# A change to a kernel

A Trainium2 kernel in raw Bass. Each change is traced through the code before it is run; then its result is given, and at the end why.

## The inputs

From the reference program:

~~~python
kernel_name = 'mk_recurrent_d1_jaxref_r4_e008f3'
_drawn_inputs = setup_inputs
def setup_inputs(seed: int=0):
    np.random.seed(seed)
    _w = jnp.asarray
    def _L0_attn_setup():
        import jax, jax.numpy as jnp
        import numpy as np
        D_MODEL = 256
        N_STATE = 256
        def _ssm_scan(A, B_x):
            a = jnp.broadcast_to(A, B_x.shape)
            def combine(c1, c2):
                a1, b1 = c1
                a2, b2 = c2
                return (a1 * a2, a2 * b1 + b2)
            _, h = jax.lax.associative_scan(combine, (a, B_x), axis=1)
            return h
        key = jax.random.key(seed)
        k_x, k_A, k_Bw, k_Bb, k_Cw, k_Cb = jax.random.split(key, 6)
        x = jax.random.normal(k_x, (8, 512, D_MODEL), dtype=jnp.float32)
        log_A = jax.random.normal(k_A, (N_STATE,), dtype=jnp.float32) * 0.1 - 1.0
        bnd_B = 1.0 / np.sqrt(D_MODEL)
        B_w = jax.random.uniform(k_Bw, (N_STATE, D_MODEL), minval=-bnd_B, maxval=bnd_B, dtype=jnp.float32)
        B_b = jax.random.uniform(k_Bb, (N_STATE,), minval=-bnd_B, maxval=bnd_B, dtype=jnp.float32)
        bnd_C = 1.0 / np.sqrt(N_STATE)
        C_w = jax.random.uniform(k_Cw, (D_MODEL, N_STATE), minval=-bnd_C, maxval=bnd_C, dtype=jnp.float32)
        C_b = jax.random.uniform(k_Cb, (D_MODEL,), minval=-bnd_C, maxval=bnd_C, dtype=jnp.float32)
        return {'x': x, 'log_A': log_A, 'B_w': B_w, 'B_b': B_b, 'C_w': C_w, 'C_b': C_b}
    _L0_attn_in = _L0_attn_setup()
    def _L0_ffn_setup():
        import jax, jax.numpy as jnp
        import numpy as np
        B, S, H, I, E, TOP_K = (1, 512, 256, 512, 8, 2)
        key = jax.random.key(seed)
        ks = jax.random.split(key, 6)
        x = jax.random.normal(ks[0], (B, S, H), dtype=jnp.float32)
        Wr = jax.random.normal(ks[1], (H, E), dtype=jnp.float32) * (1.0 / np.sqrt(H))
        br = jnp.zeros((E,), dtype=jnp.float32)
        W1 = jax.random.normal(ks[2], (E, H, I), dtype=jnp.float32) * (1.0 / np.sqrt(H))
        W3 = jax.random.normal(ks[3], (E, H, I), dtype=jnp.float32) * (1.0 / np.sqrt(H))
        W2 = jax.random.normal(ks[4], (E, I, H), dtype=jnp.float32) * (1.0 / np.sqrt(I))
        return {'x': x, 'Wr': Wr, 'br': br, 'W1': W1, 'W3': W3, 'W2': W2}
    _L0_ffn_in = _L0_ffn_setup()
    _d = {'L0_attn_x': _L0_attn_in['x'], 'L0_attn_log_A': _L0_attn_in['log_A'], 'L0_attn_B_w': _L0_attn_in['B_w'], 'L0_attn_B_b': _L0_attn_in['B_b'], 'L0_attn_C_w': _L0_attn_in['C_w'], 'L0_attn_C_b': _L0_attn_in['C_b'], 'L0_ffn_Wr': _L0_ffn_in['Wr'], 'L0_ffn_br': _L0_ffn_in['br'], 'L0_ffn_W1': _L0_ffn_in['W1'], 'L0_ffn_W3': _L0_ffn_in['W3'], 'L0_ffn_W2': _L0_ffn_in['W2']}
    _x0 = _d['L0_attn_x']
    _d['L0_attn_x'] = jax.random.normal(jax.random.fold_in(jax.random.key(seed), 1), (8, 1024, 256), dtype=_x0.dtype)
    del _x0
    return _d
def setup_inputs(seed=0):
    import zlib
    import numpy as np
    out = dict(_drawn_inputs(seed))
    spreads = {'L0_ffn_br': (0.0, 0.293)}
    factors = {'L0_attn_log_A': 64.0, 'L0_attn_B_b': 8.0, 'L0_attn_C_b': 6.491}
    for name, (base, spread) in spreads.items():
        noise = np.random.default_rng([zlib.crc32(name.encode()), seed]).standard_normal(out[name].shape)
        drawn = base * np.exp(spread * noise) if base else spread * noise
        out[name] = jnp.asarray(drawn.astype(out[name].dtype))
    for name, factor in factors.items():
        out[name] = (out[name] * factor).astype(out[name].dtype)
    return out
~~~

## The kernel

This version passes the check below. Parts that the changes do not touch are left out, as marked.

~~~python
from contextlib import ExitStack, contextmanager
import concourse.bass as bass
from concourse import mybir
P = 128
BATCH, SEQ, D = 8, 1024, 256
E, I = 8, 512
N_STATE = 256
EPS = 1e-5
T = BATCH * SEQ
TILES = T // P
CT = 4
CHUNKS = TILES // CT
CW = CT * P
KD = D // P
ROW = D + 2
KI = I // P
KN = N_STATE // P
TW = 2 * P
PAIR_TILES = 2 * T // TW
# ... lines 20 to 26 left out
W_COLS = 2 * KD * I + KI * D
W3_AT, W2_AT = KD * I, 2 * KD * I
W_PARTS = ((0, KD * I), (W3_AT, KD * I), (W2_AT, KI * D))
LO_AT = W2_AT
# ... lines 31 to 53 left out
def loop(eng, start, end, step):
    with eng.Fori(0, (end - start) // step) as n:
        yield n * step + start
def build(nc, x, log_A, B_w, B_b, C_w, C_b, Wr, br, W1, W3, W2, out):
    f32, f32r, bf16, i32 = mybir.dt.float32, mybir.dt.float32r, mybir.dt.bfloat16, mybir.dt.int32
    ALU, ACT, AX = mybir.AluOpType, mybir.ActivationFunctionType, mybir.AxisListType
    x_v = x.rearrange("b (j p) d -> p (b j) d", p=P)
    out_v = out.rearrange("b (j p) d -> p (b j) d", p=P)
    xn_rows = nc.dram_tensor("xn_rows", [T + TW, ROW], f32).ap()
    xn_v = xn_rows[0:T, 0:D].rearrange("(j p) d -> p j d", p=P)
    weights_v = xn_rows[0:T, D:ROW].rearrange("(j p) k -> p j k", p=P)
    y_rows = nc.dram_tensor("y_rows", [T + TW, D], f32).ap()
    y_v = y_rows[0:T, :].rearrange("(j p) d -> p j d", p=P)
    ctx = ExitStack()
    with ctx:
        def sb(name, shape, dt, where=ctx):
            return where.enter_context(nc.sbuf_tensor(name, shape, dt))
        def sem(name):
            return ctx.enter_context(nc.semaphore(name))
        x_kept = sb("x_kept", [P, LOADED_AGAIN[0] * CT, D], f32)
        h_sb = sb("h_sb", [P, BATCH * KN * SEQ], f32)
        ident = sb("ident", [P, P], f32)
        token_idx = sb("token_idx", [P, SLOT_TILES], i32)
        choice_of = sb("choice_of", [P, SLOT_TILES], f32)
        plan = sb("plan", [P, PLAN], i32)
        token_at = sb("token_at", [P, SLOT_TILES], i32)
        weights = sb("weights", [P, TILES, 2], f32)
        A_sb = sb("A_sb", [P, KN], f32)
        Bb_sb = sb("Bb_sb", [P, KN], f32)
        late_x = ExitStack()
        x_late = sb("x_late", [P, len(LOADED_AGAIN) * CT, D], f32, late_x)
        with ExitStack() as head:
            xnT = sb("xnT", [P, CHUNKS, KD, CW], f32, head)
            scratch = sb("scratch", [P, 2 * CT * D], f32, head)
            BwT = sb("BwT", [P, KD, N_STATE], f32, head)
            Wr_sb = sb("Wr_sb", [P, KD, E], f32, head)
            Wr_q = sb("Wr_q", [P, KD, Q], f32, head)
            stats = sb("stats", [P, 4, CT, 6], f32, head)
            meanvar = sb("meanvar", [P, CHUNKS, CT, 2], f32, head)
            rstd = sb("rstd", [P, CHUNKS, CT], f32, head)
            shift = sb("shift", [P, CHUNKS, CT], f32, head)
            br_sb = sb("br_sb", [P, E], f32, head)
            eps_sb = sb("eps_sb", [P, 1], f32, head)
            zero_bf = sb("zero_bf", [P, 2 * SLOT_TILES], bf16, head)
        with ExitStack() as mid:
# ... lines 99 to 113 stand in the diff
            Cb_raw = sb("Cb_raw", [P, D], f32, tail)
            Cw_raw = sb("Cw_raw", [P, KD, N_STATE], f32, tail)
            CwT = sb("CwT", [P, KN * D], f32, tail)
            pad_to_weights = sb("pad_to_weights", [P, W_COLS - 2 * KN * D - 3 * D - P], f32, tail)
            yy = sb("yy", [P, CHUNKS, CT * D], f32, tail)
        late_x.close()
        with ExitStack() as odd:
            odd_raw = sb("odd_raw", [P, W_COLS], f32, odd)
            odd_W = sb("odd_W", [P, 2 * W_COLS], f32r, odd)
            odd_xh = sb("odd_xh", [P, KD * P], f32r, odd)
            odd_xl = sb("odd_xl", [P, KD * P], f32r, odd)
            odd_h = sb("odd_h", [P, I], f32, odd)
            odd_hh = sb("odd_hh", [P, I], f32r, odd)
            odd_hl = sb("odd_hl", [P, I], f32r, odd)
            odd_y = sb("odd_y", [P, D], f32, odd)
            odd_y_low = sb("odd_y_low", [P, D], f32, odd)
            odd_xg = sb("odd_xg", [P, ROW], f32, odd)
        with ExitStack() as planning:
            odd_weights = sb("odd_weights", [P, 3 * W_COLS], f32, planning)
            plan_work = sb("plan_work", [P, 2 * KD * P + 3 * I], f32, planning)
        del pad_to_weights, odd_weights
        def x_of(c):
# ... lines 136 to 142 stand in the diff
            plan_cursor[0] += cols
            assert plan_cursor[0] <= plan_work.shape[1]
            return plan_work[:, at:at + cols]
        def xn_of(c):
            home = c - SECOND_USE + FIRST_USE if c >= SECOND_USE else c
            return h_sb[:, home * CT * D:(home + 1) * CT * D].rearrange("p (t d) -> p t d", t=CT)
        def wait_home(eng, c):
            if c == SECOND_USE:
                eng.wait_ge(xn_stored[FIRST_USE // 2], 32)
                eng.wait_ge(xnT_psum, FIRST_USE + CHUNKS - SECOND_USE)
        def wait_xn(eng, c):
            eng.wait_ge(xn_dve_ready, DVE_DONE[c])
            eng.wait_ge(xn_pool_ready, POOL_DONE[c])
            eng.wait_ge(xn_act_ready, ACT_DONE[c])
        zeros = xnT[:, 2, 0, 0:ROW]
        tab = [scratch[:, n * 512:(n + 1) * 512] for n in range(4)]
        cursor = [(BATCH - 1) * KN * SEQ]
        def late(cols, dt=f32):
            at = cursor[0]
            cursor[0] += cols
            assert cursor[0] <= BATCH * KN * SEQ
            v = h_sb[:, at:at + cols]
            return v if dt == f32 else v.bitcast(dt)
        Bw_raw = xnT[:, CHUNKS - 1, 0, :].rearrange("p (k d) -> p k d", k=KN)
        root, newton = xnT[:, CHUNKS - 1, 1, 0:TILES], xnT[:, CHUNKS - 1, 1, TILES:3 * TILES]
        before = late(P)
        ones = late(P)
        before_bf, ones_bf = late(P // 2, bf16), late(P // 2, bf16)
        iota_two = late(SLOT_TILES, bf16)
        iota_f = late(SLOT_TILES)
        token_val, edge_step = late(1), late(1)
        rank_desc = late(E)
        ENDS = PAIRS + 4
        slot_ends = tab[3][:, 2 * SLOT_TILES:2 * SLOT_TILES + ENDS]
        slot_ends_lo, slot_ends_hi = late(ENDS // 2, bf16), late(ENDS // 2, bf16)
        slot, edge = slot_ends[:, 0:PAIRS], slot_ends[:, PAIRS:ENDS]
        slot_lo, edge_lo = slot_ends_lo[:, 0:PAIRS], slot_ends_lo[:, PAIRS:ENDS]
        slot_hi, edge_hi = slot_ends_hi[:, 0:PAIRS], slot_ends_hi[:, PAIRS:ENDS]
        m1, m2 = late(TILES), late(TILES)
        key = tab[3][:, 512 - TILES:512]
        chosen = tab[3][:, 0:TILES * E // 2].bitcast(bf16)
        ends, starts, base = late(E), late(E), late(E)
        total_i = late(E, i32)
        logitsT = late(2 * CW)
        def one_hot_places(flat, tiles, cols):
            return flat[:, 0:tiles * 2 * cols].rearrange("p (n c k) -> p n c k", n=tiles, k=2)
# ... lines 189 to 209 left out
        bank = [ctx.enter_context(nc.psum_tensor(f"bank{n}", [P, 512], f32)) for n in range(8)]
# ... lines 211 to 213 left out
        ps_gate, ps_up, ps_xT, ps_y = (bank[0], bank[1]), (bank[2], bank[3]), bank[4], (bank[5], bank[7])
# ... lines 215 to 224 left out
        xn_dve_ready, xn_pool_ready, xn_act_ready = sem("xn_dve_ready"), sem("xn_pool_ready"), sem("xn_act_ready")
# ... lines 226 to 242 left out
        bx_psum, bx_ready = sem("bx_psum"), sem("bx_ready")
        ident_r_ready = sem("ident_r_ready")
# ... lines 245 to 248 left out
        xT_psum, xh_ready, xl_ready = sem("xT_psum"), sem("xh_ready"), sem("xl_ready")
        gate_psum, up_psum, silu_ready, h_ready = sem("gate_psum"), sem("up_psum"), sem("silu_ready"), sem("h_ready")
        hh_ready, hl_ready = sem("hh_ready"), sem("hl_ready")
# ... lines 252 to 266 left out
        def w_part(n, low, of=W_sb):
            at, cols = W_PARTS[n]
            if n == 2:
                return of[:, 2 * at:2 * (at + cols)].rearrange("p (k s d) -> p k s d", k=KI, s=2)[:, :, low, :]
            return of[:, low * LO_AT + at:low * LO_AT + at + cols]
        def raw_part(n, of=raw):
            at, cols = W_PARTS[n]
            return of[:, at:at + cols].rearrange("p (k d) -> p k d", k=KI) if n == 2 else of[:, at:at + cols]
        W_v = (W1.rearrange("e (k p) i -> p e k i", p=P), W3.rearrange("e (k p) i -> p e k i", p=P),
               W2.rearrange("e (k p) d -> p e k d", p=P))
        def load_w(eng, n, e, to=raw):
            at, cols = W_PARTS[n]
            k = W_v[n].shape[2]
            source = W_v[n][:, e, :, :] if isinstance(e, int) else W_v[n][:, bass.ds(e, 1), :, :].rearrange("p e k i -> p (e k) i")
            return eng.dma_start(to[:, at:at + cols].rearrange("p (k i) -> p k i", k=k), source)
# ... lines 282 to 285 left out
        def _(eng):
# ... lines 287 to 297 left out
            def zero_rows():
# ... lines 299 to 302 left out
                for rows in (xn_rows, y_rows):
                    cols = rows.shape[1]
                    eng.dma_start(rows[T:T + TW, :].rearrange("(t p) d -> p t d", p=P),
                                  zeros[:, 0:cols].unsqueeze(1).broadcast_to([P, 2, cols])).then_inc(rows_zeroed, 16)
# ... lines 307 to 323 left out
            for n, (at, cols, b) in enumerate(LAST_PARTS):
                t, j = slice(at // D, (at + cols) // D), (CHUNKS - 1) * CT + at // D
                eng.wait_ge(out_ready, 2 * CHUNKS - 1 + n)
                eng.dma_start(out_v[:, j:j + cols // D, :], x_of(CHUNKS - 1)[:, t, :]).then_inc(out_stored, 16)
            eng.wait_ge(out_stored, 16 * (CHUNKS - 1 + len(LAST_PARTS)))
        @block.gpsimd
        def _(eng):
# ... lines 331 to 357 left out
            for c in range(CHUNKS):
                wait_apart(eng, rstd_ready, LN_GROUP[c] + 1)
                wait_home(eng, c)
                for t in POOL_TILES[c]:
                    last = eng.tensor_scalar(xn_of(c)[:, t, :], x_of(c)[:, t, :], meanvar[:, c, t, 0:1], rstd[:, c, t:t + 1],
                                             ALU.subtract, ALU.mult)
# ... lines 364 to 372 left out
            eng.tensor_tensor(w2, w2, w1, ALU.subtract).then_inc(weights_ready, 1)
            eng.wait_ge(pairs_ready, 1)
            def count(out, numbers, limits):
                n = numbers.shape[1]
                each = compared[:, 0:n * E].rearrange("p (n e) -> p n e", e=E)
                link(eng.tensor_tensor(each, numbers.unsqueeze(2).broadcast_to([P, n, E]),
                                       limits.unsqueeze(1).broadcast_to([P, n, E]), ALU.subtract))
# ... lines 380 to 395 left out
            def switches_of(a, b):
                now, just_now = switches[:, a + 1:b + 1], switches[:, a:b]
                switched = plan_f[:, SWITCH_AT + a:SWITCH_AT + b]
                link(eng.tensor_tensor(switched, now, just_now, ALU.subtract))
# ... lines 400 to 404 left out
            link(eng.tensor_tensor(pair_starts, pair_ends, pairs, ALU.subtract))
# ... lines 406 to 431 left out
            eng.tensor_tensor(token_step, token_step, trash, ALU.subtract).then_inc(token_step_ready, 1)
# ... lines 433 to 446 left out
            def odd_experts():
                link(eng.tensor_tensor(odds_before, odd_ends, odd_of, ALU.subtract))
# ... lines 449 to 456 left out
                link(eng.tensor_tensor(same, place.unsqueeze(2).broadcast_to([P, E, E]), place_of.unsqueeze(1).broadcast_to([P, E, E]), ALU.subtract))
# ... lines 458 to 489 left out
            def add_rows(rows, y):
                return eng.indirect_dma_start(out=y_rows, out_offset=rows, in_=y, in_offset=None, bounds_check=T + TW - 1, oob_is_err=True,
# ... lines 492 to 534 left out
        def _(eng):
# ... lines 536 to 540 left out
            def keep_xnT(c):
                eng.wait_ge(xnT_psum, c + 1)
                for k in range(KD):
                    last = eng.activation(xnT[:, c, k, :], bank[c % 2 * 2 + k][:, :], ACT.Copy)
                last.then_inc(xnT_ready, 1)
            def keep_logits(g):
# ... lines 547 to 549 left out
                eng.activation(logitsT[:, g % 2 * CW:(g % 2 + 1) * CW], ps_logitsT[:, :], ACT.Copy).then_inc(logitsT_ready, 1)
# ... lines 551 to 569 left out
            eng.activation(BwT[:, :, :], bank[5][:, :].rearrange("p (k n) -> p k n", k=KD), ACT.Copy).then_inc(BwT_ready, 1)
            eng.wait_ge(small_loaded, 64)
            eng.activation(Wr_q[:, :, 0:E], Wr_sb[:, :, :], ACT.Copy).then_inc(Wr_ready, 1)
# ... lines 573 to 597 left out
            keep_logits(CHUNKS // 4 - 1)
            for m in range(KN):
                keep_bx(BX_EARLY - 1, m)
            for pos in range(BX_EARLY, BX_BEFORE):
                if pos == BX_EARLY + 1:
                    eng.wait_ge(top2_ready, 2)
                    eng.activation(weights[:, :, 1], m2, ACT.Exp).then_inc(ratio_ready, 1)
                if pos == BX_EARLY + 2:
                    eng.activation(A_sb[:, :], A_sb[:, :], ACT.Sigmoid).then_inc(A_ready, 1)
                    eng.activation(shift[:, 0, 0:1], eps_sb[:, :], ACT.Silu)
                    eng.wait_ge(weights_ready, 1)
                    eng.dma_start(weights_v, weights[:, :, :], allow_slow_non_contiguous=True).then_inc(w_stored, 16)
                for m in range(KN):
                    keep_bx(pos, m)
            for pos in range(BX_BEFORE, BX_AFTER):
                for m in range(KN):
                    keep_bx(pos, m)
            def high(n):
                eng.activation(w_part(n, 0), raw_part(n), ACT.Copy).then_inc(w_high[n], 1)
            def switch_at(i):
                if isinstance(i, int) and i == XG_RING:
                    eng.wait_ge(plan_ready, 6)
                return planned(eng, SWITCH_AT + i, E - 1)
            def load_next(n, switch):
                e = planned(eng, PAIR_EXPERT_AT + switch, E - 1)
                wait_apart(eng, w_low[n], switch)
                load_w(eng, n, e).then_inc(raw_loaded[n], 16)
            def high_if(switch, n):
                with eng.If(switch > 0):
                    eng.wait_ge(raw_loaded[n], switch * 16 + 16)
                    high(n)
                    for m in ((), (0, 1), (2,))[n]:
                        load_next(m, switch + 1)
            eng.wait_ge(xn_dve_ready, DVE_DONE[CHUNKS - 1])
            eng.wait_ge(xn_pool_ready, POOL_DONE[CHUNKS - 1])
            eng.activation(ident_r[:, :], ident[:, :], ACT.Copy).then_inc(ident_r_ready, 1)
            eng.wait_ge(table_psum, 1)
            for n in range(3):
                eng.wait_ge(raw_loaded[n], 16)
                high(n)
            eng.wait_ge(tables_ready, 1)
            eng.wait_ge(choice_ready, 1)
            eng.wait_ge(plan_ready, 4)
            for pos in range(BX_AFTER, CHUNKS - 1):
                for m in range(KN):
                    keep_bx(pos, m)
# ... lines 644 to 650 stand in the diff
                eng.wait_ge(gate_psum, 2 * i + (n + 1))
                eng.activation(hbuf[:, n * 512:(n + 1) * 512], ps_gate[n][:, :], ACT.Silu).then_inc(silu_ready, 1)
            def h_high(i, r, n):
                eng.wait_ge(h_ready, 2 * i + (n + 1))
                eng.activation(hh[:, r, n * 512:(n + 1) * 512], hbuf[:, n * 512:(n + 1) * 512], ACT.Copy).then_inc(hh_ready, 1)
            def keep_y_low(i):
                eng.wait_ge(slot_weighed, i + 1)
                for t in range(2):
                    eng.activation(y_low[:, t, :], ps_y[t][:, D:2 * D], ACT.Identity, scale=w_slot[:, bass.ds(2 * i + t, 1)]).then_inc(y_low_ready, 1)
            def keep_C():
                eng.wait_ge(c_loaded, 48)
                eng.wait_ge(rows_cleared, 1)
                eng.activation(Cb_rows[CB_ROWS[1]:CB_ROWS[1] + 1, 0:D], Cb_raw[CB_ROWS[1]:CB_ROWS[1] + 1, :], ACT.Copy).then_inc(Cb_hi_ready, 1)
                for n in range(2):
                    eng.activation(Cb_rows[0:1, n * D:(n + 1) * D], Cb_raw[0:1, :], ACT.Copy).then_inc(Cb_ready, 1)
                eng.wait_ge(CwT_psum, 1)
                eng.activation(CwT[:, :], bank[6][:, :], ACT.Copy).then_inc(CwT_ready, 1)
            def odd_load(j):
                wait_apart(eng, odd_plan_ready, 1)
                if not isinstance(j, int) or j:
                    wait_apart(eng, odd_w_low, 3 * j)
                e = planned(eng, ODD_EXPERT_AT + j, E - 1)
                for n in range(3):
                    load_w(eng, n, e, odd_raw).then_inc(odd_raw_loaded, 16)
            def odd_high(j, n):
                eng.wait_ge(odd_raw_loaded, 48 * j + 48)
                eng.activation(w_part(n, 0, odd_W), raw_part(n, odd_raw), ACT.Copy).then_inc(odd_w_high, 1)
            def odd_piece(n, j):
                if n == 4:
                    eng.wait_ge(odd_xT_psum, j + 1)
                    eng.activation(odd_xh[:, :], ps_odd[:, 0:KD * P], ACT.Copy).then_inc(odd_xh_ready, 1)
                elif n in (5, 6):
                    eng.wait_ge(odd_up_psum, 2 * j + (n - 4))
                    eng.activation(odd_h[:, (n - 5) * D:(n - 4) * D], ps_odd[:, 0:D], ACT.Silu).then_inc(odd_silu_ready, 1)
                elif n == 7:
                    eng.wait_ge(odd_hT_psum, j + 1)
                    eng.activation(odd_hh[:, :], ps_odd[:, :], ACT.Copy).then_inc(odd_hh_ready, 1)
            def odd_keep_y_low(j):
                eng.wait_ge(odd_weighed, j + 1)
                eng.wait_ge(odd_done, j + 1)
                eng.activation(odd_y_low[:, :], ps_odd[:, D:2 * D], ACT.Identity, scale=w_slot[:, 2 * PAIR_TILES:2 * PAIR_TILES + 1]).then_inc(odd_y_low_ready, 1)
            def expert_step(i, n, y=True, gate=True, xT=True, odd=None, odd_ended=None):
                r = n % 2
                if y:
                    switch = switch_at(i)
                if xT:
                    switch_next = switch_at(i + 2)
                if y:
                    eng.wait_ge(tile_done, i)
                    keep_y_low(i - 1)
                    high_if(switch, 2)
                if odd_ended is not None:
                    odd_keep_y_low(odd_ended)
                if odd is not None:
# ... lines 705 to 722 left out
            x_high(0, first_xh)
# ... lines 724 to 763 left out
        def _(eng):
# ... lines 765 to 804 left out
            def scale_one():
                while scaled[0] < can_scale[0] and not DVE_TILES[scaled[0]]:
                    scaled[0] += 1
                if scaled[0] < can_scale[0]:
                    c = scaled[0]
                    wait_home(eng, c)
                    for t in DVE_TILES[c]:
                        last = eng.tensor_scalar(xn_of(c)[:, t, :], x_of(c)[:, t, :], meanvar[:, c, t, 0:1], rstd[:, c, t:t + 1],
                                                 ALU.subtract, ALU.mult)
# ... lines 814 to 837 left out
            def top2(a, b):
# ... lines 839 to 849 left out
                eng.tensor_tensor(m2[:, at], m2[:, at], m1[:, at], ALU.subtract).then_inc(top2_ready, 1)
# ... lines 851 to 864 left out
            link(eng.tensor_tensor(T3, T0, counts, ALU.subtract))
# ... lines 866 to 870 left out
            link(eng.tensor_tensor(starts, ends, halves_of, ALU.subtract))
# ... lines 872 to 891 left out
            def one_hots(out, index, tiles, cols):
                iota = iota_two[:, 0:2 * cols].rearrange("p (c k) -> p c k", k=2).unsqueeze(1).broadcast_to([P, tiles, cols, 2])
                two = index.rearrange("p (n k) -> p n k", k=2).unsqueeze(2).broadcast_to([P, tiles, cols, 2])
# ... lines 895 to 898 left out
                    eng.wait_ge(onehot_used, b - OH_RING + 1)
                def compare_hi():
                    one_hots(R_ring[r], slot_hi[:, at], BATCH_TILES, SLOT_TILES)
                link(one_hots(L_ring[r], slot_lo[:, at], BATCH_TILES, P), compare_hi)
                flat = L_ring[r].rearrange("p n c k -> p (n c k)")
                eng.tensor_scalar(flat, flat, token_val, None, ALU.mult).then_inc(onehot_ready, 1)
            def edge_tiles():
                one_hots(edge_R, edge_hi, 2, SLOT_TILES)
            link(one_hots(edge_L, edge_lo, 2, P), edge_tiles)
            last_edges = edge_L[:, 1, :, 1]
            eng.tensor_scalar(last_edges, last_edges, edge_step, None, ALU.mult).then_inc(edges_ready, 1)
            batch(0)
            eng.wait_ge(hist_psum, 1)
            eng.tensor_copy(hist, ps_hist[:, 0:SLOT_TILES]).then_inc(hist_ready, 1)
            batch(1)
            batch(2)
            eng.wait_ge(cum_psum, 1)
            link(eng.tensor_tensor_scan(t0, ones[:, 0:1].broadcast_to([P, SLOT_TILES]), ps_cum[:, SLOT_TILES:2 * SLOT_TILES], 0.0, ALU.mult, ALU.add))
            link(eng.tensor_tensor(t0, t0, ps_cum[:, SLOT_TILES:2 * SLOT_TILES], ALU.subtract))
            eng.tensor_tensor(cum, t0, ps_cum[:, 0:SLOT_TILES], ALU.add).then_inc(cum_ready, 1)
            for b in range(3, BATCHES):
                batch(b)
            eng.wait_ge(token_step_ready, 1)
            eng.wait_ge(table_psum, 1)
            first, second = ps_val[:, 0:SLOT_TILES], ps_val[:, SLOT_TILES:2 * SLOT_TILES]
            link(eng.tensor_copy(val, first))
            link(eng.tensor_tensor(val, val, second, ALU.add))
            link(eng.scalar_tensor_tensor(out=t0, in0=val, scalar=1.0, in1=token_step, op0=ALU.is_ge, op1=ALU.mult))
            link(eng.tensor_tensor(val, val, trash, ALU.add))
            eng.tensor_tensor(token_idx[:, :], t0, val, ALU.add).then_inc(tables_ready, 1)
            eng.tensor_scalar(choice_of[:, :], second, 1.0, None, ALU.is_ge).then_inc(choice_ready, 1)
            def low(n):
                eng.tensor_tensor(w_part(n, 1), raw_part(n), w_part(n, 0).bitcast(f32), ALU.subtract).then_inc(w_low[n], 1)
            def switch_at(i):
                if isinstance(i, int) and i == XG_RING:
                    eng.wait_ge(plan_ready, 6)
                return planned(eng, SWITCH_AT + i, E - 1)
            def low_if(switch, n):
                with eng.If(switch > 0):
                    eng.wait_ge(w_high[n], switch + 1)
                    low(n)
            def weigh(at, rows, column):
                return eng.scalar_tensor_tensor(out=w_slot[:, at], in0=rows[:, D + 1:D + 2], scalar=choice_of[:, bass.ds(column, 1)],
                                                in1=rows[:, D:D + 1], op0=ALU.mult, op1=ALU.add)
            def x_low(i, q, high=xh, low=xl):
                if isinstance(i, int) and i == XG_RING:
# ... lines 945 to 951 stand in the diff
            odd_slot = slice(2 * PAIR_TILES, 2 * PAIR_TILES + 1)
            def odd_low(j, n):
                eng.wait_ge(odd_w_high, 3 * j + (n + 1))
                eng.tensor_tensor(w_part(n, 1, odd_W), raw_part(n, odd_raw), w_part(n, 0, odd_W).bitcast(f32), ALU.subtract).then_inc(odd_w_low, 1)
            def odd_piece(n, j):
                if n == 4:
                    if isinstance(j, int):
                        eng.wait_ge(odd_plan_ready, 2)
                    column = planned(eng, COLUMN_AT + PAIR_TILES + j, SLOT_TILES - 1)
                    eng.wait_ge(odd_xh_ready, j + 1)
                    eng.tensor_tensor(odd_xl[:, :], ps_odd[:, 0:KD * P], odd_xh[:, :].bitcast(f32), ALU.subtract).then_inc(odd_xl_ready, 1)
                    weigh(odd_slot, odd_xg, column).then_inc(odd_weighed, 1)
                elif n in (5, 6):
                    half = odd_h[:, (n - 5) * D:(n - 4) * D]
                    eng.wait_ge(odd_silu_ready, 2 * j + (n - 4))
                    eng.tensor_tensor(half, half, ps_odd[:, D:2 * D], ALU.mult).then_inc(odd_h_ready, 1)
                elif n == 7:
                    eng.wait_ge(odd_hh_ready, j + 1)
                    eng.tensor_tensor(odd_hl[:, :], ps_odd[:, :], odd_hh[:, :].bitcast(f32), ALU.subtract).then_inc(odd_hl_ready, 1)
            def odd_add_y(j):
                eng.wait_ge(odd_y_low_ready, j + 1)
                if not isinstance(j, int) or j:
                    eng.wait_ge(odd_stored, 16 * j)
                eng.scalar_tensor_tensor(out=odd_y[:, :], in0=ps_odd[:, 0:D], scalar=w_slot[:, odd_slot], in1=odd_y_low[:, :], op0=ALU.mult,
                                         op1=ALU.add).then_inc(odd_y_ready, 1)
            def mul_up(i, n):
                eng.wait_ge(silu_ready, 2 * i + (n + 1))
                eng.wait_ge(up_psum, 2 * i + (n + 1))
                half = hbuf[:, n * 512:(n + 1) * 512]
                eng.tensor_tensor(half, half, ps_up[n][:, :], ALU.mult).then_inc(h_ready, 1)
            def h_low(i, r, n):
                cols = slice(n * 512, (n + 1) * 512)
                eng.wait_ge(hh_ready, 2 * i + (n + 1))
                eng.tensor_tensor(hl[:, r, cols], hbuf[:, cols], hh[:, r, cols].bitcast(f32), ALU.subtract).then_inc(hl_ready, 1)
            def add_y(i, r, stored):
                for t in range(2):
                    eng.wait_ge(y_low_ready, 2 * i + (t + 1))
                    if stored is not None and t == 0:
                        eng.wait_ge(y_stored[r], stored)
                    last = eng.scalar_tensor_tensor(out=y_sb[:, r, t, :], in0=ps_y[t][:, 0:D], scalar=w_slot[:, bass.ds(2 * i + t, 1)],
                                                    in1=y_low[:, t, :], op0=ALU.mult, op1=ALU.add)
                last.then_inc(y_ready, 1)
            def expert_step(i, n, stored=None, switched=True, w2=True, gate=True, xT=True, odd=None, odd_ended=None):
                r = n % 2
                if switched:
                    low_if(switch_at(i), 2)
                if w2:
                    add_y(i - 1, 1 - r, stored)
                if odd_ended is not None:
                    odd_add_y(odd_ended)
                if odd is not None:
                    odd_piece(n, odd)
                if not gate:
                    return
                if xT:
                    switch_next = switch_at(i + 2)
                mul_up(i + 1, 0)
                if xT:
                    low_if(switch_next, 0)
                mul_up(i + 1, 1)
                if xT:
                    x_low(i + 2, (n + 2) % XG_RING)
                h_low(i + 1, 1 - r, 0)
                if xT:
                    low_if(switch_next, 1)
                h_low(i + 1, 1 - r, 1)
                if odd is not None and n in (2, 3, 4):
                    odd_low(odd, n - 2)
            eng.wait_ge(first_asked, 1)
            for n in range(2):
                eng.wait_ge(w_high[n], 1)
                low(n)
            eng.wait_ge(choice_ready, 1)
            eng.wait_ge(plan_ready, 4)
            def count(out, numbers, limits, scratch):
                n, of = numbers.shape[1], limits.shape[1]
                each = scratch[:, 0:n * of].rearrange("p (n e) -> p n e", e=of)
                link(eng.tensor_tensor(each, numbers.unsqueeze(2).broadcast_to([P, n, of]), limits.unsqueeze(1).broadcast_to([P, n, of]), ALU.is_ge))
                eng.tensor_reduce(out, each, AX.X, ALU.add).then_inc(counts_ready, 1)
            switch = switch_at(0)
            for n in range(2):
                low_if(switch, n)
            x_low(0, 0, first_xh, first_xl)
# ... lines 1035 to 1040 left out
            low(2)
# ... lines 1042 to 1088 left out
            link(eng.tensor_tensor(Cb_rows[low_row, D:2 * D], Cb_raw[low_row, :], Cb_rows[low_row, 0:D].bitcast(f32), ALU.subtract))
            eng.tensor_tensor(Cb_rows[low_row, 0:D], Cb_raw[low_row, :], Cb_rows[low_row, 0:D].bitcast(f32), ALU.subtract).then_inc(Cb_ready, 1)
            expert_step(last, GROUP - 1, 16 * (last - 7) + in_ring(GROUP - 1), gate=False, xT=False)
            add_y(last, 1, 16 * (last - 7) + in_ring(GROUP))
            def apply(c, at, cols, b, done):
                two = yy[:, c, at:at + cols]
                eng.wait_ge(s_psum, done)
                eng.tensor_tensor(two, two, bank[b][:, 0:cols], ALU.mult).then_inc(u_ready, 1)
            def add_x(c, at, cols, done):
# ... lines 1098 to 1100 left out
                x_g = x_of(c).rearrange("p t d -> p (t d)")[:, at:at + cols]
                eng.tensor_tensor(x_g, yy[:, c, at:at + cols], x_g, ALU.add).then_inc(out_ready, 1)
# ... lines 1103 to 1111 left out
            for n, (at, cols, b) in enumerate(LAST_PARTS):
                apply(c, at, cols, b, 2 * c + 1 + n)
                if n == 0:
                    add_x(c - 1, 512, 512, 2 * c)
                add_x(c, at, cols, 2 * c + 1 + n)
        @block.tensor
        def _(eng):
            eng.wait_ge(consts_ready, 1)
            eng.wait_ge(bw_loaded, 16)
            for k in range(KD):
# ... lines 1122 to 1124 left out
            def transpose_xn(c):
# ... lines 1126 to 1128 left out
                for k in range(KD):
# ... lines 1130 to 1132 left out
            def router(g):
# ... lines 1134 to 1138 left out
                for k in range(KD):
                    for q in range(4):
                        last = eng.matmul(ps_logitsT[q * Q:(q + 1) * Q, :], Wr_q[:, k, :], xnT[:, 4 * g + q, k, :],
                                          start=k == 0, stop=k == KD - 1)
# ... lines 1143 to 1151 left out
            def bx_half(pos, m, between=lambda n: None, ks=range(KD)):
# ... lines 1153 to 1161 left out
                for k in ks:
                    last = eng.matmul(bank[b][:, :], BwT[:, k, m * P:(m + 1) * P], xnT[:, c, k, :], start=k == 0, stop=k == KD - 1)
                    if k == KD - 1:
                        last.then_inc(bx_psum, 1)
                    between(m * KD + k)
# ... lines 1167 to 1195 left out
            bx_half(BX_EARLY + 3, 0)
            eng.wait_ge(slots_ready, 1)
            for g in range(4):
                last = eng.transpose(ps_edges[:, g * P:(g + 1) * P], tab[0][:, g * P:(g + 1) * P], ident[:, :])
            last.then_inc(edges_psum, 1)
            bx_half(BX_EARLY + 3, 1)
            make_bx(BX_EARLY + 4)
            eng.wait_ge(edges_ready, 1)
            for g in range(4):
                last = eng.matmul(ps_hist[:, 0:SLOT_TILES], edge_L[:, g // 2, :, g % 2], edge_R[:, g // 2, :, g % 2], start=g == 0, stop=g == 3)
            last.then_inc(hist_psum, 1)
            eng.matmul(ps_val[:, 0:2 * SLOT_TILES], zero_bf[:, 0:P], zero_bf[:, :], start=True, stop=False)
            def cumulate():
                eng.wait_ge(hist_ready, 1)
                eng.matmul(ps_cum[:, 0:SLOT_TILES], before, hist, start=True, stop=False)
                eng.matmul(ps_cum[:, 0:SLOT_TILES], ident[:, :], hist, start=False, stop=True)
                eng.matmul(ps_cum[:, SLOT_TILES:2 * SLOT_TILES], ones, hist, start=True, stop=True).then_inc(cum_psum, 1)
            def invert(b):
                eng.wait_ge(onehot_ready, b + 1)
                for n in range(BATCH_TILES):
                    for k in range(2):
                        last = eng.matmul(ps_val[:, k * SLOT_TILES:(k + 1) * SLOT_TILES], L_ring[b % OH_RING][:, n, :, k],
                                          R_ring[b % OH_RING][:, n, :, k], start=False, stop=False)
                last.then_inc(onehot_used, 1)
            for pos in range(BX_BEFORE, BX_AFTER):
                def some_batches(n):
                    at, of = (pos - BX_BEFORE) * KN * KD + n, (BX_AFTER - BX_BEFORE) * KN * KD
                    for b in range(at * BATCHES // of, (at + 1) * BATCHES // of):
                        invert(b)
                        if b == 0:
                            cumulate()
                make_bx(pos, between=some_batches)
            eng.matmul(ps_val[:, 0:2 * SLOT_TILES], zero_bf[:, 0:P], zero_bf[:, :], start=False, stop=True).then_inc(table_psum, 1)
            for pos in range(BX_AFTER, CHUNKS - 1):
                make_bx(pos)
            bx_half(CHUNKS - 1, 0)
            def transpose_x(r, loaded):
                eng.wait_ge(xg_loaded[r], loaded)
                for k in range(KD):
                    for t in range(2):
                        last = eng.transpose(ps_xT[:, k * TW + t * P:k * TW + (t + 1) * P].bitcast(f32r),
                                             xg[:, r, t, k * P:(k + 1) * P].bitcast(f32r), ident_r[:, :])
                last.then_inc(xT_psum, 1)
            def product(o, w_at, done, high_x=xh, low_x=xl):
                for m in range(KI):
                    part = o[m // 2][:, m % 2 * TW:(m % 2 + 1) * TW]
# ... lines 1242 to 1248 stand in the diff
                    if m % 2:
                        last.then_inc(done, 1)
            def gate(i):
                eng.wait_ge(silu_ready, 2 * i)
                eng.wait_ge(xl_ready, i + 1)
                product(ps_gate, 0, gate_psum)
            def up(i):
                eng.wait_ge(h_ready, 2 * i)
                eng.wait_ge(hl_ready, 2 * i)
                product(ps_up, W3_AT, up_psum)
            def down(i, r, first=False):
                eng.wait_ge(hl_ready, 2 * i + 2)
                if first:
                    eng.wait_ge(h_ready, 3)
                else:
                    eng.wait_ge(y_ready, i)
                for t in range(2):
                    for k in range(KI):
                        at = 2 * (W2_AT + k * D)
                        h_h, h_l = (h[:, r, k * TW + t * P:k * TW + (t + 1) * P] for h in (hh, hl))
                        eng.matmul(ps_y[t][:, :], h_h, W_sb[:, at:at + 2 * D], start=k == 0, stop=False)
                        last = eng.matmul(ps_y[t][:, 0:D], h_l, W_sb[:, at:at + D], start=False, stop=k == KI - 1)
                last.then_inc(tile_done, 1)
            def odd_transpose_x(j):
                eng.wait_ge(odd_xg_loaded, 16 * j + 16)
                if not isinstance(j, int) or j:
                    eng.wait_ge(odd_y_ready, j)
                for k in range(KD):
                    last = eng.transpose(ps_odd[:, k * P:(k + 1) * P].bitcast(f32r), odd_xg[:, k * P:(k + 1) * P].bitcast(f32r), ident_r[:, :])
                last.then_inc(odd_xT_psum, 1)
            def odd_gate_up(j, half):
                if half:
                    eng.wait_ge(odd_h_ready, 2 * j + 1)
                else:
                    eng.wait_ge(odd_xl_ready, j + 1)
                    eng.wait_ge(odd_w_low, 3 * j + 2)
                for n, w_at in enumerate((0, W3_AT)):
                    part = ps_odd[:, n * D:(n + 1) * D]
                    for k in range(KD):
                        at = w_at + k * I + half * D
                        x_h, x_l = odd_xh[:, k * P:(k + 1) * P], odd_xl[:, k * P:(k + 1) * P]
                        high, low = odd_W[:, at:at + D], odd_W[:, LO_AT + at:LO_AT + at + D]
                        eng.matmul(part, x_h, high, start=k == 0, stop=False)
                        eng.matmul(part, x_h, low, start=False, stop=False)
                        last = eng.matmul(part, x_l, high, start=False, stop=k == KD - 1)
                last.then_inc(odd_up_psum, 1)
            def odd_transpose_h(j):
                eng.wait_ge(odd_h_ready, 2 * j + 2)
                for k in range(KI):
                    last = eng.transpose(ps_odd[:, k * P:(k + 1) * P], odd_h[:, k * P:(k + 1) * P], ident[:, :])
                last.then_inc(odd_hT_psum, 1)
            def odd_down(j):
                eng.wait_ge(odd_hl_ready, j + 1)
                eng.wait_ge(odd_w_low, 3 * j + 3)
                for k in range(KI):
                    at = 2 * (W2_AT + k * D)
                    eng.matmul(ps_odd[:, :], odd_hh[:, k * P:(k + 1) * P], odd_W[:, at:at + 2 * D], start=k == 0, stop=False)
                    last = eng.matmul(ps_odd[:, 0:D], odd_hl[:, k * P:(k + 1) * P], odd_W[:, at:at + D], start=False, stop=k == KI - 1)
                last.then_inc(odd_done, 1)
            def odd_piece(n, j):
                if n == 3:
                    odd_transpose_x(j)
                elif n in (4, 5):
                    odd_gate_up(j, n - 4)
                elif n == 6:
                    odd_transpose_h(j)
                elif n == 7:
                    odd_down(j)
            def transpose_C():
                eng.wait_ge(c_loaded, 48)
                eng.wait_ge(odd_y_ready, ODD_TILES)
                for m in range(KN):
                    for k in range(KD):
# ... lines 1322 to 1327 left out
            eng.wait_ge(xl_ready, 1)
            product(ps_gate, 0, gate_psum, first_xh, first_xl)
            transpose_x(1, 32)
            eng.wait_ge(bx_ready, 2 * CHUNKS)
            product(ps_up, W3_AT, up_psum, first_xh, first_xl)
# ... lines 1333 to 1352 left out
            def states_out(c):
                h_g = h_half(c // 2 * 2, c % 2)
                last_chunk = c == CHUNKS - 1
                for n, (at, cols, b) in enumerate(LAST_PARTS if last_chunk else ((0, 2 * D, S_BANKS[c % 4][0]), (2 * D, 2 * D, S_BANKS[c % 4][1]))):
# ... lines 1357 to 1359 left out
                    eng.matmul(bank[b][:, 0:cols], pick[:, :], Cb_rows[:, 0:cols], start=True, stop=False)
                    for t in range(at // D, (at + cols) // D):
                        o = bank[b][:, t * D - at:(t + 1) * D - at]
                        for m in range(KN):
                            last = eng.matmul(o, h_g[:, m, t * P:(t + 1) * P], CwT[:, m * D:(m + 1) * D],
                                              start=False, stop=(t + 1) * D == at + cols and m == KN - 1)
# ... lines 1366 to 1391 left out
~~~

## The check

Each version is built for the chip and then run in the instruction-level simulator with its race detector on. The run must end, and the outputs must be finite and agree with the reference within bounds. A version can fail by a data race, a semaphore race, a deadlock, NaN or inf, wrong values, a read of memory that it has not written, or a refusal by the build. The simulator fills memory that was never written with NaN and refuses most reads of bytes that still belong to an earlier tile. The race detector takes semaphore waits and drains, with what follows from them, as order. Queue order serves between TensorE's matmuls and transposes, except in the row-tile case below; on another engine it does not order a compute instruction's write after an earlier compute instruction's read, whatever the distance. It also counts as data races, when nothing orders them, two engines on one PSUM bank and 32-partition quadrant, reads included; two matmuls from different row tiles of one tiling mode into one bank and quadrant; and two Pool instructions in which different Q7 cores both read or both write the same 16 partitions, the cores being counted from each operand's start partition. A wait on an engine's compute instruction covers its earlier compute instructions. Most reads of SBUF or PSUM bytes last written under another tensor's name are refused, padding included.

## Change 1, to the kernel above

~~~diff
--- before.py
+++ after.py
@@ -99,15 +99,12 @@
             raw = sb("raw", [P, W_COLS], f32, mid)
             W_sb = sb("W_sb", [P, 2 * W_COLS], f32r, mid)
             xg = sb("xg", [P, XG_RING, 2, ROW], f32, mid)
-            xh = sb("xh", [P, KD * TW], f32r, mid)
-            xl = sb("xl", [P, KD * TW], f32r, mid)
             hbuf = sb("hbuf", [P, KI * TW], f32, mid)
-            hh = sb("hh", [P, 2, KI * TW], f32r, mid)
-            hl = sb("hl", [P, 2, KI * TW], f32r, mid)
+            parts = sb("parts", [P, 5488], f32r, mid)
             y_sb = sb("y_sb", [P, Y_RING, 2, D], f32, mid)
+            ident_r = sb("ident_r", [P, P], f32r, mid)
             y_low = sb("y_low", [P, 2, D], f32, mid)
             w_slot = sb("w_slot", [P, SLOT_TILES], f32, mid)
-            ident_r = sb("ident_r", [P, P], f32r, mid)
         with ExitStack() as tail:
             pick = sb("pick", [P, P], f32r, tail)
             Cb_rows = sb("Cb_rows", [P, 2 * D], f32r, tail)
@@ -136,7 +133,14 @@
             first = LOADED_AGAIN[0]
             x_c, at = (x_kept, c) if c < first else (x_late, c - first)
             return x_c[:, at * CT:(at + 1) * CT, :]
-        first_xh, first_xl = (odd_W[:, n * KD * TW:(n + 1) * KD * TW] for n in range(2))
+        X_STEP, H_STEP = 288, 1040
+        def x_part(at):
+            return parts[:, at:at + KD * X_STEP].rearrange("p (k n) -> p k n", k=KD)[:, :, 0:TW]
+        def h_part(at):
+            return parts[:, at:at + 2 * H_STEP].rearrange("p (r n) -> p r n", r=2)[:, :, 0:KI * TW]
+        xh, xl = x_part(32), x_part(672)
+        hh, hl = h_part(1232), h_part(3408)
+        first_xh, first_xl = (odd_W[:, n * KD * TW:(n + 1) * KD * TW].rearrange("p (k n) -> p k n", k=KD) for n in range(2))
         plan_cursor = [0]
         def plan_place(cols):
             at = plan_cursor[0]
@@ -644,7 +648,7 @@
             keep_bx(CHUNKS - 1, 0)
             def x_high(i, to=xh):
                 eng.wait_ge(xT_psum, i + 1)
-                eng.activation(to[:, :], ps_xT[:, :], ACT.Copy).then_inc(xh_ready, 1)
+                eng.activation(to, ps_xT[:, :].rearrange("p (k n) -> p k n", k=KD), ACT.Copy).then_inc(xh_ready, 1)
             def silu(i, n):
                 if not isinstance(i, int) or i:
                     eng.wait_ge(hl_ready, 2 * i + (n - 1))
@@ -945,7 +949,7 @@
                     eng.wait_ge(plan_ready, 6)
                 column = planned(eng, COLUMN_AT + i, SLOT_TILES - 2)
                 eng.wait_ge(xh_ready, i + 1)
-                eng.tensor_tensor(low[:, :], ps_xT[:, :], high[:, :].bitcast(f32), ALU.subtract).then_inc(xl_ready, 1)
+                eng.tensor_tensor(low, ps_xT[:, :].rearrange("p (k n) -> p k n", k=KD), high.bitcast(f32), ALU.subtract).then_inc(xl_ready, 1)
                 for t in range(2):
                     last = weigh(bass.ds(2 * i + t, 1), xg[:, q, t, :], column + t)
                 last.then_inc(slot_weighed, 1)
@@ -1242,7 +1246,7 @@
                     for k in range(KD):
                         at = w_at + k * I + m * P
                         high, low = W_sb[:, at:at + P], W_sb[:, LO_AT + at:LO_AT + at + P]
-                        x_h, x_l = high_x[:, k * TW:(k + 1) * TW], low_x[:, k * TW:(k + 1) * TW]
+                        x_h, x_l = high_x[:, k, :], low_x[:, k, :]
                         eng.matmul(part, high, x_h, start=k == 0, stop=False)
                         eng.matmul(part, low, x_h, start=False, stop=False)
                         last = eng.matmul(part, high, x_l, start=False, stop=k == KD - 1)
~~~

### Trace

1. The diff, hunk by hunk.
 - Allocation in `mid`: `xh`, `xl`, `hh` and `hl` go. `parts` [P, 5488] f32r comes in after `hbuf`, and `ident_r` moves from the end to between `y_sb` and `y_low`.
 - Views: `x_part` and `h_part` cut strided views from `parts`. `first_xh` and `first_xl` become 3-D views of `odd_W`.
 - `x_high` (ScalarE): 3-D output, and PSUM bank 4 read in the same shape.
 - `x_low` (VectorE): the same for its three operands.
 - `product` (TensorE): `high_x[:, k, :]` instead of a column slice.
 - No semaphore changes.

2. Do the views inside `parts` overlap? KD=2, TW=256, KI*TW=1024.
 - `xh`: 32..288 and 320..576.
 - `xl`: 672..928 and 960..1216.
 - `hh`: 1232..2256 and 2272..3296.
 - `hl`: 3408..4432 and 4448..5472.
 - The raw slice of `xl` runs to 1248, past 1232, but `[:, :, 0:TW]` stops its use at 1216. The last slice ends at 3408+2080=5488, the width. They are disjoint and in bounds.

3. Are the new operands legal? Dim 0 is still the partition. `x_high` reads `ps_xT` as [P,2,256] into [P,2,256] with row step 288. `x_low` has one PSUM input and writes SBUF. `high.bitcast(f32)` keeps a 4-byte element. The matmul slice `[:, k, :]` is 256 contiguous columns. `h_high` uses `hh[:, r, n * 512:(n + 1) * 512]`, and `hh` stays 3-D, so that line still fits. Element order in all of them equals the old one.

4. Overlays come next. `head` closes before `mid` opens, and both start where `x_late` ends, so they share addresses. Head, in 4-byte columns:
 - `xnT` 0..16384 (16*2*512);
 - `scratch` 16384..18432;
 - `BwT` 18432..18944 (2*256);
 - `Wr_sb` ..18960, then `Wr_q` (Q=32, four groups over 128 partitions) ..19024;
 - `stats` ..19120, `meanvar` ..19248, `rstd` and `shift` ..19376, then `br_sb`, `eps_sb`, `zero_bf`.

5. Mid after the change: `raw` 0..3072, `W_sb` ..9216, `xg` 516*XG_RING, `hbuf` 1024, `parts` 5488, `y_sb` 512*Y_RING, then `ident_r`. Its start is 15728+516*XG_RING+512*Y_RING. The ring constants stand in left-out lines, so the printed code has to bound them.
 - `y_sb` is indexed by `r = n % 2`, which suggests Y_RING=2. `(n + 2) % XG_RING` with the lookahead to i+2 suggests XG_RING=4.
 - With 4 and 2, the old order put `ident_r` at 9216+2064+5120+1024+1024+512+w_slot. With SLOT_TILES=136 (128 pair halves plus 8 more columns, inferred) that is 19096..19224, over `stats` and `meanvar`. This agrees with the waits in front of its write, `xn_dve_ready` and `xn_pool_ready`: the last readers of `meanvar`.
 - A ring sum of 5 would have put the old `ident_r` near 18584, inside `BwT`, and the earlier version could not have passed.
 - A sum of 7 would make the old mid about 78,944 bytes. With `h_sb` 65,536, x 65,536 and about 2,700 of small tensors, that is about 212,700 before `plan`, against about 208 KiB. `plan` alone holds well over 100 columns. So the sum is 6.

6. New place of `ident_r`, with 4 and 2: 15728+2064+1024=18816, up to 18944. That is the last 128 columns of `BwT`, namely `BwT[:, 1, 128:256]`. Other splits of a sum of 6 move it by 4 columns or so. Is `BwT` dead when `ident_r` is written?

7. The writer is ScalarE: `eng.activation(ident_r[:, :], ident[:, :], ACT.Copy).then_inc(ident_r_ready, 1)`. Before it stand the `keep_bx` calls for positions below BX_AFTER and the two xn waits. Those show that earlier bx matmuls are finished, and that xn is scaled. After it, the same queue still has `for pos in range(BX_AFTER, CHUNKS - 1)` and `keep_bx(CHUNKS - 1, 0)`.

8. The reader is TensorE: `eng.matmul(bank[b][:, :], BwT[:, k, m * P:(m + 1) * P], ...)`. With k=1, m=1 it reads exactly those 128 columns. After `table_psum`, TensorE runs `make_bx(pos)` for pos from BX_AFTER to CHUNKS-2, which covers m=1, then `bx_half(CHUNKS - 1, 0)`. The m=0 half alone would miss the bytes. The m=1 half of the last chunk must come later too, since `bx_ready` is awaited at 2*CHUNKS; its line is left out.

9. Does anything order the write after those reads? `ident_r` is written before ScalarE waits on `table_psum`, and no wait in front of it counts the later `bx_psum` increments. Does anything hold the reads back until after the write? TensorE must take `ident_r_ready` before `transpose_x`, but the printed `make_bx` loop precedes that. The engines are independent, and the Trainium skill's overview states that they synchronise only through semaphores. So write and read of the same SBUF bytes are unordered for the positions of the `make_bx` loop from BX_AFTER on. If that loop were empty, the last chunk's m=1 half would meet identity bytes under the wrong name instead.

10. Likely timing: two fp32 matmuls of 512 columns for m=0 take longer than one ScalarE copy plus the `ident_r` copy. The write then tends to land before the k=1, m=1 read, which would also read bytes last written as `ident_r`. The same instruction pair is the unordered pair.

11. Other places, briefly.
 - `hbuf` now lies at 11280..12304, over `xnT` chunks 11 and 12. Its first `silu` waits `gate_psum`, after the first product; where the last chunk's m=1 half stands is left out.
 - `parts` lies at 12304..17792, over late `xnT` chunks and `scratch`. The first tile goes to `odd_W`, and `transpose_x(1, 32)` precedes `eng.wait_ge(bx_ready, 2 * CHUNKS)`.
 - `y_low` and `w_slot` lie over small head tensors. `x_low(0, ...)` writes `w_slot` after `choice_ready`, past `table_psum`, so `zero_bf` is finished.
 - Space: mid is 19592*4=78,368 bytes against a head of about 78,084, about 284 bytes more at the peak. With 133,744 of fixed tensors it fits if PLAN is at most about 170, a constant not printed, so the exact total cannot be formed.

12. Weighing. The views and operands are sound. The moved `ident_r` lands on weights that later bx matmuls still read, with no wait between, on every schedule while the BX_AFTER loop is not empty. A stale read of `BwT` is the near rival, since both faults show at the same accesses, and a space refusal is a smaller one. The layout rests on inferred ring sizes. The forecast is a data race on those SBUF bytes.

Verdict before the run: it fails with a data race (chance of passing: 10 in 100).

### Result

The version failed with a data race.

~~~text
RaceCondition: Single-core race (core 0)
WRITE(ident_r) without proper synchronization with prior op READ(BwT) which is PE instruction #385, but this WRITE is only synchronized with PE instructions through #372.
Prior Instruction I-11042 :  PE Matmult out=[dt.float32@bank1_set:[[512, 128], [1, 512]]] in=[dt.float32@xnT_set+14848:[[16384, 128], [1, 512]], dt.float32@BwT_set+384:[[512, 128], [1, 128]]] start_tensor_calc=False stop_tensor_calc=True tile_size=(128, 128) tile_position=(0, 0)  update:S[bx_psum]++1
Current Instruction I-2927 : ACT Activation wait:S[xn_pool_ready]>=15 out=[dt.float32r@ident_r_set:[[128, 128], [1, 128]]] in=[dt.float32@ident_set:[[128, 128], [1, 128]], 0, 1, 0] func=ActivationFunctionType.Copy  update:S[ident_r_ready]++1
~~~

## Trying a fix

Steps 6 to 9 found it: the ACT write of `ident_r` is ordered only through PE #372, while PE #385 reads `BwT_set+384`, the block placed under it. `ident_r` must leave `BwT`; `y_low`, written after `tile_done`, can give half its room without moving `w_slot`.

~~~diff
--- before.py
+++ after.py
@@ -103,6 +103,7 @@
             parts = sb("parts", [P, 5488], f32r, mid)
             y_sb = sb("y_sb", [P, Y_RING, 2, D], f32, mid)
+            y_low_0 = sb("y_low_0", [P, D], f32, mid)
             ident_r = sb("ident_r", [P, P], f32r, mid)
-            y_low = sb("y_low", [P, 2, D], f32, mid)
+            y_low = (y_low_0, sb("y_low_1", [P, D], f32, mid))
             w_slot = sb("w_slot", [P, SLOT_TILES], f32, mid)
         with ExitStack() as tail:
@@ -661,5 +662,5 @@
                 eng.wait_ge(slot_weighed, i + 1)
                 for t in range(2):
-                    eng.activation(y_low[:, t, :], ps_y[t][:, D:2 * D], ACT.Identity, scale=w_slot[:, bass.ds(2 * i + t, 1)]).then_inc(y_low_ready, 1)
+                    eng.activation(y_low[t][:, :], ps_y[t][:, D:2 * D], ACT.Identity, scale=w_slot[:, bass.ds(2 * i + t, 1)]).then_inc(y_low_ready, 1)
             def keep_C():
                 eng.wait_ge(c_loaded, 48)
@@ -994,5 +995,5 @@
                         eng.wait_ge(y_stored[r], stored)
                     last = eng.scalar_tensor_tensor(out=y_sb[:, r, t, :], in0=ps_y[t][:, 0:D], scalar=w_slot[:, bass.ds(2 * i + t, 1)],
-                                                    in1=y_low[:, t, :], op0=ALU.mult, op1=ALU.add)
+                                                    in1=y_low[t][:, :], op0=ALU.mult, op1=ALU.add)
                 last.then_inc(y_ready, 1)
             def expert_step(i, n, stored=None, switched=True, w2=True, gate=True, xT=True, odd=None, odd_ended=None):
~~~

With the trace's layout, `ident_r` moves from 18816 to 19072..19200, over `stats` and `meanvar`, whose readers its xn waits cover. The first half of `y_low` takes the `BwT` bytes and is written only after `tile_done`. The total and the place of `w_slot` stay. Risks are a left-out use of `y_low`, and a second race hidden by the first, most likely where `hl` now covers more of `scratch`. A pass is likelier than not. Chance of passing: 77 in 100.

The patched version passed the check.

The pass confirms that the new place of `ident_r` is ordered in the simulator; the patched version was not run on a chip. It cures the fault by moving the bytes apart and adds no wait. It keeps the strided views and gives up only `y_low` as one tensor. The columns, and the waits covering the readers of `stats` and `meanvar`, rested on left-out lines; the pass fits them but does not print them.

## Why change 1 failed

The check's rule decides: only waits and drains, with what follows from them, order accesses of two engines, and the skill's overview has engines synchronise only through semaphores. Before the change `ident_r` stood last in `mid`, above `BwT`, so no bx matmul read beneath it. A chip could be harmed (not run): a late bx matmul could read identity values as weights.

The trace in hindsight. The forecast was right. Step 6 decided it, with steps 7 to 9 supplying writer, reader and missing wait. Step 10 is not borne out for the reported pair: "The write then tends to land before the k=1, m=1 read"; the message has the matmul as the prior instruction and the write as the current one. Whether later reads followed the write is not shown. Step 5's ring sizes and SLOT_TILES=136 were inferred, and both runs fit the placement they gave. Steps 8 and 9 rested partly on left-out lines for the last m=1 half. The space doubt in step 11 is settled, since the version built and ran; the other places named there raised no race in the patched version.

To carry over. When tensors in a scope that reuses a closed scope's addresses are reordered or resized, recompute the columns of each tensor that moved or grew, and check that its first write is ordered after the last reads and writes of whatever now lies beneath.
